# Adaptive FFN with a top-2 expert mixture: ordering of the shared gate-scaled buffer on the Vector engine, and weight readiness waits in the unrolled tail of the pipelined expert loop

A Trainium2 kernel in raw Bass, reviewed for correctness before it was run.

## The reference

~~~python
import numpy as np
import jax
import jax.numpy as jnp
def _softmax(x, axis=-1):
    return jax.nn.softmax(x, axis=axis)
def _gelu(x):
    return jax.nn.gelu(x, approximate=True)
def _silu(x):
    return jax.nn.silu(x)
def _sigmoid(x):
    return jax.nn.sigmoid(x)
def _layernorm(x, axis=-1, eps=1e-05):
    m = jnp.mean(x, axis=axis, keepdims=True)
    v = jnp.var(x, axis=axis, keepdims=True)
    return (x - m) / jnp.sqrt(v + eps)
def _scatter_add(tgt, idx, src, axis=0):
    return tgt.at[idx].add(src)
def _segment_sum(src, seg, n):
    return jax.ops.segment_sum(src, seg, n)
kernel_name = 'mk_adaln_ffn_d1_seqx_r8_3c47c7'
def setup_inputs(seed: int=0):
    np.random.seed(seed)
    _w = jnp.asarray
    def _rec_inputs():
        import jax
        import jax.numpy as jnp
        _rk = jax.random.key(seed)
        x = -0.0002928 + 1 * jax.random.normal(jax.random.fold_in(_rk, 1), (2, 512, 128), jnp.float32)
        _lenS = 512 - jax.random.randint(jax.random.fold_in(_rk, 7), (2,), 0, max(1, 512 // 4) + 1, jnp.int32)
        _lenS2 = 512 - jax.random.randint(jax.random.fold_in(_rk, 8), (2,), 0, max(1, 512 // 4) + 1, jnp.int32)
        cond_256 = -0.106481 + 1.03144 * jax.random.normal(jax.random.fold_in(_rk, 11), (2, 32), jnp.float32)
        return (x, cond_256)
    x, cond_256 = _rec_inputs()
    def _L0_cond_setup():
        import jax, jax.numpy as jnp
        import numpy as np
        TOP_K = 2
        EPS = 1e-06
        B, S, H, G, E, M = (2, 256, 128, 32, 8, 256)
        key = jax.random.key(seed)
        ks = jax.random.split(key, 16)
        s_h = 1.0 / np.sqrt(H)
        s_g = 1.0 / np.sqrt(G)
        s_m = 1.0 / np.sqrt(M)
        return {'x': jax.random.normal(ks[0], (B, S, H), jnp.float32), 'genre_embed': jax.random.normal(ks[1], (B, 1, G), jnp.float32), 'rms_w': jnp.ones((H,), jnp.float32), 'wg_W': jax.random.normal(ks[2], (H, E), jnp.float32) * s_h, 'wg_b': jnp.zeros((E,), jnp.float32), 'gg_W': jax.random.normal(ks[3], (G, E), jnp.float32) * s_g, 'gg_b': jnp.zeros((E,), jnp.float32), 'W1': jax.random.normal(ks[4], (E, H, M), jnp.float32) * s_h, 'b1': jnp.zeros((E, M), jnp.float32), 'W2': jax.random.normal(ks[5], (E, M, M), jnp.float32) * s_m, 'b2': jnp.zeros((E, M), jnp.float32), 'W3': jax.random.normal(ks[6], (E, M, H), jnp.float32) * s_m, 'b3': jnp.zeros((E, H), jnp.float32)}
    _L0_cond_all = _L0_cond_setup()
    _L0_cond_in = {k: v for k, v in _L0_cond_all.items() if k in ('rms_w', 'wg_W', 'wg_b', 'gg_W', 'gg_b', 'W1', 'b1', 'W2', 'b2', 'W3', 'b3')}
    del _L0_cond_all
    def _L0_ffn_setup():
        import jax, jax.numpy as jnp
        import numpy as np
        FEATURES = 128
        D_IN = 128
        def fp8_gemm_optimized(x, input_scale, kernel, kernel_scale):
            s_in = input_scale[0]
            s_k = kernel_scale[0]
            x_q = (x.astype(jnp.float32) / s_in).astype(jnp.float8_e4m3fn)
            k_q = (kernel.astype(jnp.float32) / s_k).astype(jnp.float8_e4m3fn)
            y = jnp.dot(x_q.astype(jnp.float32), k_q.astype(jnp.float32), preferred_element_type=jnp.float32)
            return y * (s_in * s_k)
        key = jax.random.key(seed)
        kx, kk, kb = jax.random.split(key, 3)
        x = jax.random.normal(kx, (4, 1024, D_IN), dtype=jnp.float32)
        limit = np.sqrt(6.0 / (D_IN + FEATURES)).astype(np.float32)
        kernel = jax.random.uniform(kk, (D_IN, FEATURES), dtype=jnp.float32, minval=-limit, maxval=limit).astype(jnp.bfloat16)
        input_scale = jnp.ones((1,), dtype=jnp.float32)
        kernel_scale = jnp.ones((1,), dtype=jnp.float32)
        bias = jnp.zeros((FEATURES,), dtype=jnp.bfloat16)
        return {'x': x, 'kernel': kernel, 'input_scale': input_scale, 'kernel_scale': kernel_scale, 'bias': bias}
    _L0_ffn_all = _L0_ffn_setup()
    _L0_ffn_in = {k: v for k, v in _L0_ffn_all.items() if k in ('kernel', 'input_scale', 'kernel_scale', 'bias')}
    del _L0_ffn_all
    return {'x': x, 'cond_256': cond_256, 'L0_cond_rms_w': _L0_cond_in['rms_w'], 'L0_cond_wg_W': _L0_cond_in['wg_W'], 'L0_cond_wg_b': _L0_cond_in['wg_b'], 'L0_cond_gg_W': _L0_cond_in['gg_W'], 'L0_cond_gg_b': _L0_cond_in['gg_b'], 'L0_cond_W1': _L0_cond_in['W1'], 'L0_cond_b1': _L0_cond_in['b1'], 'L0_cond_W2': _L0_cond_in['W2'], 'L0_cond_b2': _L0_cond_in['b2'], 'L0_cond_W3': _L0_cond_in['W3'], 'L0_cond_b3': _L0_cond_in['b3'], 'L0_ffn_kernel': _L0_ffn_in['kernel'], 'L0_ffn_input_scale': _L0_ffn_in['input_scale'], 'L0_ffn_kernel_scale': _L0_ffn_in['kernel_scale'], 'L0_ffn_bias': _L0_ffn_in['bias']}
def reference(x, cond_256, L0_cond_rms_w, L0_cond_wg_W, L0_cond_wg_b, L0_cond_gg_W, L0_cond_gg_b, L0_cond_W1, L0_cond_b1, L0_cond_W2, L0_cond_b2, L0_cond_W3, L0_cond_b3, L0_ffn_kernel, L0_ffn_input_scale, L0_ffn_kernel_scale, L0_ffn_bias):
    import jax
    import jax.numpy as jnp
    def _L0_cond_ref(x, genre_embed, rms_w, wg_W, wg_b, gg_W, gg_b, W1, b1, W2, b2, W3, b3):
        import jax, jax.numpy as jnp
        import numpy as np
        TOP_K = 2
        EPS = 1e-06
        E = W1.shape[0]
        var = jnp.mean(x * x, axis=-1, keepdims=True)
        xn = rms_w * (x * jax.lax.rsqrt(var + EPS))
        gate = xn @ wg_W + wg_b + (genre_embed @ gg_W + gg_b)
        gate_w = jax.nn.softmax(gate, axis=-1)
        topk_w, topk_i = jax.lax.top_k(gate_w, TOP_K)
        cw = jnp.sum(jax.nn.one_hot(topk_i, E, dtype=x.dtype) * topk_w[..., None], axis=-2)
        h1 = jax.nn.relu(jnp.einsum('bsh,ehm->bsem', x, W1) + b1)
        h2 = jax.nn.relu(jnp.einsum('bsem,emn->bsen', h1, W2) + b2)
        out_e = jnp.einsum('bsen,enh->bseh', h2, W3) + b3
        return jnp.einsum('bseh,bse->bsh', out_e, cw)
    def _L0_ffn_ref(x, kernel, input_scale, kernel_scale, bias):
        import jax, jax.numpy as jnp
        import numpy as np
        FEATURES = 128
        D_IN = 128
        def fp8_gemm_optimized(x, input_scale, kernel, kernel_scale):
            s_in = input_scale[0]
            s_k = kernel_scale[0]
            x_q = (x.astype(jnp.float32) / s_in).astype(jnp.float8_e4m3fn)
            k_q = (kernel.astype(jnp.float32) / s_k).astype(jnp.float8_e4m3fn)
            y = jnp.dot(x_q.astype(jnp.float32), k_q.astype(jnp.float32), preferred_element_type=jnp.float32)
            return y * (s_in * s_k)
        dtype = jnp.bfloat16
        x = x.astype(dtype)
        orig_shape = x.shape
        x2 = x.reshape(-1, x.shape[-1])
        y = fp8_gemm_optimized(x2, input_scale, kernel, kernel_scale)
        y = y.astype(dtype) + bias
        return y.reshape(orig_shape[:-1] + (FEATURES,))
    x = x + _L0_ffn_ref(_L0_cond_ref(x, cond_256[:, None, :], L0_cond_rms_w, L0_cond_wg_W, L0_cond_wg_b, L0_cond_gg_W, L0_cond_gg_b, L0_cond_W1, L0_cond_b1, L0_cond_W2, L0_cond_b2, L0_cond_W3, L0_cond_b3), L0_ffn_kernel, L0_ffn_input_scale, L0_ffn_kernel_scale, L0_ffn_bias)
    return x
_drawn_inputs = setup_inputs
def setup_inputs(seed=0):
    import zlib
    import numpy as np
    out = dict(_drawn_inputs(seed))
    spreads = {'L0_cond_rms_w': (1.0, 0.2),
     'L0_cond_wg_b': (0.0, 0.1),
     'L0_cond_gg_b': (0.0, 0.1),
     'L0_cond_b1': (0.0, 0.323),
     'L0_cond_b2': (0.0, 0.1),
     'L0_cond_b3': (0.0, 0.1),
     'L0_ffn_bias': (0.0, 0.1)}
    factors = {}
    for name, (base, spread) in spreads.items():
        noise = np.random.default_rng([zlib.crc32(name.encode()), seed]).standard_normal(out[name].shape)
        drawn = base * np.exp(spread * noise) if base else spread * noise
        out[name] = jnp.asarray(drawn.astype(out[name].dtype))
    for name, factor in factors.items():
        out[name] = (out[name] * factor).astype(out[name].dtype)
    return out
~~~

## The kernel before

This version failed with a data race:

~~~text
RaceCondition: Single-core race (core 0)
WRITE(h2_cw) without proper synchronization with prior op READ(h2_cw) which is DVE instruction #83, but this WRITE is only synchronized with DVE instructions through #82.
Prior Instruction I-699 : DVE TensorTensor wait:S[h2_hi_ready]>=3 out=[dt.float32r@h2_lo_set:[[2048, 128], [1, 1024]]] in=[dt.float32@h2_cw_set:[[1024, 128], [1, 1024]], dt.float32@h2_hi_set:[[2048, 128], [1, 1024]]] op=AluOpType.subtract  update:S[h2_lo_ready]++1
Current Instruction I-738 : DVE TensorTensor out=[dt.float32@h2_cw_set:[[1024, 128], [1, 1024]]] in=[dt.float32@h2_set+1024:[[2048, 128], [1, 1024]], dt.float32@cw_bc_set:R[DVE_tmp_747][[8192, 128], [0, 2], [1, 512]]] op=AluOpType.mult  update:S[h2_scaled]++1
~~~

~~~python
from contextlib import ExitStack
import concourse.bass as bass
from concourse import mybir
from concourse.alu_op_type import AluOpType as ALU
ACT = mybir.ActivationFunctionType
AX = mybir.AxisListType
F32 = mybir.dt.float32
F32R = mybir.dt.float32r
BF16 = mybir.dt.bfloat16
I32 = mybir.dt.int32
P = 128
WARM_UP = 6
EPS = 1e-6
EXPONENT_BITS = 0x7F800000
F8_LEAST_NORMAL = 2.0 ** -6
F8_ROUNDER = 1.5 * 2.0 ** 20
F8_LARGEST = 464.0
BF16_OVERFLOW = 7.319348e35
def adaln_ffn(nc, x, cond, rms_w, wg_W, wg_b, gg_W, gg_b, W1, b1, W2, b2, W3, b3,
              ffn_kernel, input_scale, kernel_scale, ffn_bias, out):
    B, S, H = x.shape
    E, _, M = W1.shape
    G = gg_W.shape[0]
    T = B * S // P
    HT = T // 2
    N = HT * P
    MT = M // P
    U = 2 * E
    PB = P // B
    assert (H, B, MT, N, G, E) == (P, 2, 2, 512, 32, 8)
    LOOP_FROM, LOOP_TURNS = 4, 2
    LOOP_END = LOOP_FROM + 4 * LOOP_TURNS
    x_tokens = x.rearrange("b (q t) h -> (b q) t h", t=T)
    out_tokens = out.rearrange("b (q t) h -> (b q) t h", t=T)
    TAIL = {U - 4: (E - 2, 0), U - 3: (E - 1, 0), U - 2: (E - 2, 1), U - 1: (E - 1, 1)}
    def place(u):
        expert, half = TAIL.get(u, (u // 2, u % 2))
        return expert, expert % 2, half, u % 2
    def loop_place(i, n):
        return i * 2 + n // 2, n // 2 % 2, n % 2, n % 2
    def wait(engine, sem, value):
        if not isinstance(value, int) or value > 0:
            engine.wait_ge(sem, value)
    with ExitStack() as ctx:
        def sb(name, shape, dt):
            return ctx.enter_context(nc.sbuf_tensor(name, shape, dt))
        def sem(name):
            return ctx.enter_context(nc.semaphore(name))
        x_tok = sb("x_tok", [P, T, H], F32)
        x_hi = sb("x_hi", [P, 2, N], F32R)
        x_lo = sb("x_lo", [P, 2, N], F32R)
        ident = sb("ident", [P, P], F32)
        w_raw = [sb("w1_raw", [P, 2, 1, M], F32), sb("w2_raw", [P, 2, MT, M], F32), sb("w3_raw", [P, 2, MT, H], F32)]
        w_hi = [sb("w1_hi", [P, 2, 1, M], F32R), sb("w2_hi", [P, 2, MT, M], F32R), sb("w3_hi", [P, 2, MT, H], F32R)]
        w_lo = [sb("w1_lo", [P, 2, 1, M], F32R), sb("w2_lo", [P, 2, MT, M], F32R), sb("w3_lo", [P, 2, MT, H], F32R)]
        bias_rows = sb("bias_rows", [2 * E * MT, P], F32)
        bias_cols = sb("bias_cols", [P, 2, E, MT], F32)
        bias_slot = sb("bias_slot", [P, 2, 2, MT], F32)
        b3_sb = sb("b3_sb", [E, H], F32)
        h1 = sb("h1", [P, 2, MT, N], F32)
        h1_hi = sb("h1_hi", [P, 2, MT, N], F32R)
        h1_lo = sb("h1_lo", [P, 2, MT, N], F32R)
        h2 = sb("h2", [P, 2, MT, N], F32)
        h2_cw = sb("h2_cw", [P, MT, N], F32)
        h2_hi = sb("h2_hi", [P, 2, MT, N], F32R)
        h2_lo = sb("h2_lo", [P, 2, MT, N], F32R)
        warm = sb("warm", [P, N], BF16)
        x_sq = sb("x_sq", [P, T, H], F32)
        sum_sq = sb("sum_sq", [P, T], F32)
        var_eps = sb("var_eps", [P, T], F32)
        minus_half = sb("minus_half", [P, T], F32)
        inv_rms = sb("inv_rms", [P, T], F32)
        rms_col = sb("rms_col", [P, 1], F32)
        wg_raw = sb("wg_raw", [P, E], F32)
        wg_scaled = sb("wg_scaled", [P, E], F32)
        wg_hi = sb("wg_hi", [P, E], F32R)
        wg_lo = sb("wg_lo", [P, E], F32R)
        condT = sb("condT", [G, B], F32)
        genre_lhs = sb("genre_lhs", [G + 2, P], F32)
        genre_rhs = sb("genre_rhs", [G + 2, E], F32)
        gate_bias = sb("gate_bias", [P, E], F32)
        order = sb("order", [P, T, E], F32)
        logits = sb("logits", [P, T, E], F32)
        shifted = sb("shifted", [P, T, E], F32)
        top = sb("top", [P, T], F32)
        prob = sb("prob", [P, T, E], F32)
        prob_sum = sb("prob_sum", [P, T], F32)
        prob_inv = sb("prob_inv", [P, T], F32)
        second = sb("second", [P, T], F32)
        ties = sb("ties", [P, T, E], F32)
        first_of = sb("first_of", [P, T], F32)
        chosen1 = sb("chosen1", [P, T, E], F32)
        chosen2 = sb("chosen2", [P, T, E], F32)
        rest = sb("rest", [P, T, E], F32)
        cw = sb("cw", [P, T, E], F32)
        cw_T = sb("cw_T", [E, T * P], F32)
        cw_row = sb("cw_row", [1, E, T * P], F32)
        cw_bc = sb("cw_bc", [P, E, T * P], F32)
        s_in = sb("s_in", [P, 1], F32)
        s_k = sb("s_k", [P, 1], F32)
        s_hi = sb("s_hi", [P, 2], F32R)
        s_lo = sb("s_lo", [P, 2], F32)
        inv = sb("inv", [P, 2], F32)
        inv_hi = sb("inv_hi", [P, 2], F32R)
        inv_rest = sb("inv_rest", [P, 2], F32)
        inv_err = sb("inv_err", [P, 2], F32)
        inv_lo = sb("inv_lo", [P, 2], F32)
        one = sb("one", [P, 2], F32)
        s_both = sb("s_both", [P, 1], F32)
        k_raw = sb("k_raw", [P, H], BF16)
        k_q = sb("k_q", [P, H], BF16)
        bias_bc = sb("bias_bc", [P, H], BF16)
        first_mix = sb("first_mix", [P, 2, N], F32)
        cond_out = sb("cond_out", [P, 2, N], BF16)
        zeros = sb("zeros", [P, H], BF16)
        q_a = sb("q_a", [P, 2, N], F32)
        q_v = sb("q_v", [P, 2, N], F32)
        q_m = sb("q_m", [P, 2, N], I32)
        q_r = sb("q_r", [P, 2, N], F32)
        q_s = sb("q_s", [P, 2, N], F32)
        cond_q = sb("cond_q", [P, 2, N], BF16)
        nan_q = sb("nan_q", [P, 2, N], BF16)
        k_nan = sb("k_nan", [P, H], BF16)
        y_bf = sb("y_bf", [P, 2, N], BF16)
        y_biased = sb("y_biased", [P, 2, N], BF16)
        y_out = sb("y_out", [P, 2, N], F32)
        def bank(name):
            return ctx.enter_context(nc.psum_tensor(name, [P, N], F32))
        acc = [bank("acc0"), bank("acc1")]
        z1 = [bank("z1_0"), bank("z1_1")]
        z2 = [bank("z2_0"), bank("z2_1")]
        misc = [bank("misc0"), bank("misc1")]
        x_loaded = [sem("x_loaded0"), sem("x_loaded1")]
        w_loaded = [[sem(f"w{l + 1}_loaded{p}") for p in range(2)] for l in range(3)]
        gate_w_loaded = sem("gate_w_loaded")
        genre_loaded = sem("genre_loaded")
        bias_loaded = sem("bias_loaded")
        b3_loaded = sem("b3_loaded")
        ffn_loaded = sem("ffn_loaded")
        ffn_bias_loaded = sem("ffn_bias_loaded")
        warm_ready = sem("warm_ready")
        zeroed = sem("zeroed")
        ident_ready = sem("ident_ready")
        consts_ready = sem("consts_ready")
        genre_lhs_ready = sem("genre_lhs_ready")
        xT_ready = sem("xT_ready")
        x_hi_ready = sem("x_hi_ready")
        x_lo_ready = sem("x_lo_ready")
        x_sq_ready = sem("x_sq_ready")
        var_ready = sem("var_ready")
        inv_rms_ready = sem("inv_rms_ready")
        wg_split = sem("wg_split")
        gate_bias_ps = sem("gate_bias_ps")
        gate_bias_ready = sem("gate_bias_ready")
        bias_cols_ps = sem("bias_cols_ps")
        logits_ps = sem("logits_ps")
        shifted_ready = sem("shifted_ready")
        prob_ready = sem("prob_ready")
        cw_ready = sem("cw_ready")
        cwT_ps = sem("cwT_ps")
        cwT_ready = sem("cwT_ready")
        cw_row_loaded = sem("cw_row_loaded")
        cw_bc_ready = sem("cw_bc_ready")
        w_hi_ready = [sem(f"w{l + 1}_hi_ready") for l in range(3)]
        w_lo_ready = [sem(f"w{l + 1}_lo_ready") for l in range(3)]
        bias_slot_ready = sem("bias_slot_ready")
        z1_ready = sem("z1_ready")
        z2_ready = sem("z2_ready")
        l3_done = sem("l3_done")
        h1_ready = sem("h1_ready")
        h1_hi_ready = sem("h1_hi_ready")
        h1_lo_ready = sem("h1_lo_ready")
        h2_ready = sem("h2_ready")
        h2_scaled = sem("h2_scaled")
        h2_hi_ready = sem("h2_hi_ready")
        h2_lo_ready = sem("h2_lo_ready")
        last_lo_ready = sem("last_lo_ready")
        dve_chain = sem("dve_chain")
        k_q_ready = sem("k_q_ready")
        first_mixed = sem("first_mixed")
        scales_ready = sem("scales_ready")
        cond_ready, qa_ready, qv_ready, qm_ready, qr_ready, qs_ready, cond_q_ready = (
            sem(n) for n in ("cond_ready", "qa_ready", "qv_ready", "qm_ready", "qr_ready", "qs_ready", "cond_q_ready"))
        piece_chain = [sem("piece_chain0"), sem("piece_chain1")]
        QUOTIENT, ROUNDED = 3, 7
        nan_ready = [sem("nan_ready0"), sem("nan_ready1")]
        y_ps = [sem("y_ps0"), sem("y_ps1")]
        y_bf_ready = [sem("y_bf_ready0"), sem("y_bf_ready1")]
        y_out_ready = [sem("y_out_ready0"), sem("y_out_ready1")]
        stored = sem("stored")
        PIECES = ((0, 0, N), (1, 0, N // 2), (1, N // 2, N))
        OUT_ORDER = ((0, 0, N, 1), (1, 0, N // 2, 1), (1, N // 2, N, 2))
        y_bank = {(0, 0): misc[0], (1, 0): misc[1], (1, N // 2): z1[0]}
        block = ctx.enter_context(nc.Block())
        @block.sync
        def _(sp):
            def load_weights(l, expert, slot):
                W = (W1, W2, W3)[l]
                src = W[expert:expert + 1, :, :] if isinstance(expert, int) else W[bass.ds(expert, 1), :, :]
                sp.dma_start(w_raw[l][:, slot, :, :], src.rearrange("e (k p) n -> p (e k) n", p=P))\
                    .then_inc(w_loaded[l][slot], 16)
            sp.dma_start(x_tok[:, 0:HT, :], x_tokens[:, 0:HT, :]).then_inc(x_loaded[0], 16)
            load_weights(0, 0, 0)
            sp.dma_start(x_tok[:, HT:T, :], x_tokens[:, HT:T, :]).then_inc(x_loaded[1], 16)
            sp.dma_start(bias_rows[0:E * MT, :], b1.rearrange("e (m p) -> (e m) p", p=P)).then_inc(bias_loaded, 16)
            sp.dma_start(bias_rows[E * MT:2 * E * MT, :], b2.rearrange("e (m p) -> (e m) p", p=P)).then_inc(bias_loaded, 16)
            load_weights(1, 0, 0)
            load_weights(0, 1, 1)
            load_weights(2, 0, 0)
            load_weights(1, 1, 1)
            load_weights(2, 1, 1)
            with sp.Fori(0, (E - 2) // 2) as i:
                for slot in range(2):
                    for l in (0, 1, 2):
                        sp.wait_ge(w_lo_ready[l], i * 2 + (slot + 1))
                        load_weights(l, i * 2 + (2 + slot), slot)
            for h, c0, c1, n in OUT_ORDER:
                t0, t1 = h * HT + c0 // P, h * HT + c1 // P
                sp.wait_ge(y_out_ready[h], n)
                sp.dma_start(out_tokens[:, t0:t1, :], y_out[:, h, c0:c1].rearrange("p (t f) -> p t f", f=H))\
                    .then_inc(stored, 16)
            sp.wait_ge(stored, 16 * len(PIECES))
        @block.gpsimd
        def _(pool):
            pool.memset(ident[:, :], 0.0).then_inc(zeroed, 1)
            pool.wait_ge(zeroed, 1)
            pool.affine_select(out=ident[:, :], in_=ident[:, :], compare_op=ALU.not_equal, fill=1.0, base=0,
                               pattern=[[-1, P]], channel_multiplier=1).then_inc(ident_ready, 1)
            pool.memset(genre_lhs[:, :], 1.0).then_inc(consts_ready, 1)
            pool.memset(minus_half[:, :], -0.5).then_inc(consts_ready, 1)
            for e in range(E):
                pool.memset(order[:, :, e:e + 1], float(E - e)).then_inc(consts_ready, 1)
            pool.dma_start(condT[:, :], cond.rearrange("b g -> g b"), allow_slow_non_contiguous=True).then_inc(genre_loaded, 16)
            pool.dma_start(genre_rhs[0:G, :], gg_W).then_inc(genre_loaded, 16)
            pool.dma_start(genre_rhs[G:G + 1, :], wg_b.rearrange("(o e) -> o e", o=1)).then_inc(genre_loaded, 16)
            pool.dma_start(genre_rhs[G + 1:G + 2, :], gg_b.rearrange("(o e) -> o e", o=1)).then_inc(genre_loaded, 16)
            def low_part(l, expert, slot):
                pool.wait_ge(w_hi_ready[l], expert + 1)
                pool.tensor_tensor(w_lo[l][:, slot, :, :], w_raw[l][:, slot, :, :],
                                   w_hi[l][:, slot, :, :].bitcast(F32), ALU.subtract).then_inc(w_lo_ready[l], 1)
            low_part(0, 0, 0)
            pool.wait_ge(x_loaded[1], 16)
            part = x_tok[:, HT:T, :]
            pool.tensor_tensor(x_sq[:, HT:T, :], part, part, ALU.mult).then_inc(x_sq_ready, 1)
            low_part(1, 0, 0)
            pool.wait_ge(consts_ready, 2)
            pool.wait_ge(var_ready, 1)
            pool.tensor_tensor(inv_rms[:, :], var_eps[:, :], minus_half[:, :], ALU.pow).then_inc(inv_rms_ready, 1)
            low_part(0, 1, 1)
            pool.dma_start(b3_sb[:, :], b3).then_inc(b3_loaded, 16)
            pool.dma_start(k_raw[:, :], ffn_kernel).then_inc(ffn_loaded, 16)
            pool.dma_start(s_in[:, :], input_scale.partition_broadcast(P)).then_inc(ffn_loaded, 16)
            pool.dma_start(s_k[:, :], kernel_scale.partition_broadcast(P)).then_inc(ffn_loaded, 16)
            pool.dma_start(bias_bc[:, :], ffn_bias.partition_broadcast(P)).then_inc(ffn_bias_loaded, 16)
            low_part(1, 1, 1)
            low_part(0, 2, 0)
            low_part(2, 0, 0)
            pool.wait_ge(cwT_ready, 2)
            pool.dma_start(cw_row[0:1, :, :], cw_T[:, :]).then_inc(cw_row_loaded, 16)
            low_part(1, 2, 0)
            pool.wait_ge(cw_row_loaded, 16)
            pool.partition_broadcast(cw_bc[:, 1, :], cw_row[0:1, 1, :], P).then_inc(cw_bc_ready, 1)
            pool.partition_broadcast(cw_bc[:, 0, :], cw_row[0:1, 0, :], P).then_inc(cw_bc_ready, 1)
            pool.partition_broadcast(cw_bc[:, 2, :], cw_row[0:1, 2, :], P).then_inc(cw_bc_ready, 1)
            low_part(0, 3, 1)
            low_part(2, 1, 1)
            pool.partition_broadcast(cw_bc[:, 3, :], cw_row[0:1, 3, :], P).then_inc(cw_bc_ready, 1)
            low_part(1, 3, 1)
            for e in range(4, E):
                pool.partition_broadcast(cw_bc[:, e, :], cw_row[0:1, e, :], P).then_inc(cw_bc_ready, 1)
            with pool.Fori(0, LOOP_TURNS) as i:
                for s in range(LOOP_FROM, LOOP_FROM + 4):
                    k, slot = i * 2 + s // 2, s // 2 % 2
                    if s % 2 == 0:
                        low_part(0, k + 2, slot)
                        low_part(2, k, slot)
                    else:
                        low_part(1, k + 2, slot)
            low_part(2, E - 2, 0)
            low_part(2, E - 1, 1)
            pool.wait_ge(qr_ready, 1)
            pool.tensor_tensor(q_s[:, 0, :], q_v[:, 0, :], q_r[:, 0, :], ALU.add).then_inc(qs_ready, 1)
            pool.wait_ge(qs_ready, 1)
            pool.tensor_tensor(cond_q[:, 0, :], q_s[:, 0, :], q_r[:, 0, :], ALU.subtract).then_inc(cond_q_ready, 1)
        @block.scalar
        def _(act):
            act.dma_start(wg_raw[:, :], wg_W).then_inc(gate_w_loaded, 16)
            act.dma_start(rms_col[:, :], rms_w.rearrange("(p o) -> p o", o=1)).then_inc(gate_w_loaded, 16)
            def high_part(l, expert, nth, slot):
                act.wait_ge(w_loaded[l][slot], nth * 16)
                if not isinstance(expert, int) or expert >= 2:
                    used, per_expert = ((z1_ready, 2 * MT), (z2_ready, 2 * MT), (l3_done, 2))[l]
                    act.wait_ge(used, (expert - 1) * per_expert)
                act.activation(w_hi[l][:, slot, :, :], w_raw[l][:, slot, :, :], ACT.Copy).then_inc(w_hi_ready[l], 1)
            def relu1(u, bias_count, at):
                _, w_slot, _, slot = at
                act.wait_ge(bias_slot_ready, bias_count)
                wait(act, h1_lo_ready, u - 1)
                for m in range(MT):
                    act.wait_ge(z1_ready, u * 2 + (m + 1))
                    act.activation(h1[:, slot, m, :], z1[m][:, :], ACT.Relu, bias=bias_slot[:, w_slot, 0, m:m + 1])\
                        .then_inc(h1_ready, 1)
                act.wait_ge(h1_ready, u * 2 + 2)
                wait(act, z2_ready, u * 2 - 2)
                act.activation(h1_hi[:, slot, :, :], h1[:, slot, :, :], ACT.Copy).then_inc(h1_hi_ready, 1)
            def relu2(u, at):
                _, w_slot, _, slot = at
                if isinstance(u, int) and u < 4:
                    wait(act, h2_lo_ready, u - 1)
                else:
                    act.wait_ge(h2_scaled, u - 3)
                for m in range(MT):
                    act.wait_ge(z2_ready, u * 2 + (m + 1))
                    act.activation(h2[:, slot, m, :], z2[m][:, :], ACT.Relu, bias=bias_slot[:, w_slot, 1, m:m + 1])\
                        .then_inc(h2_ready, 1)
            high_part(0, 0, 1, 0)
            for h in range(2):
                act.wait_ge(xT_ready, h + 1)
                act.activation(x_hi[:, h, :], misc[h][:, :], ACT.Copy).then_inc(x_hi_ready, 1)
            high_part(1, 0, 1, 0)
            relu1(0, 1, place(0))
            high_part(0, 1, 1, 1)
            act.wait_ge(shifted_ready, 1)
            act.activation(prob[:, :, :], shifted[:, :, :], ACT.Exp).then_inc(prob_ready, 1)
            relu1(1, 1, place(1))
            high_part(1, 1, 1, 1)
            relu2(0, place(0))
            high_part(0, 2, 2, 0)
            high_part(2, 0, 1, 0)
            act.wait_ge(cwT_ps, 2)
            act.activation(cw_T[:, N:2 * N], acc[1][0:E, :], ACT.Copy).then_inc(cwT_ready, 1)
            for s in range(1, LOOP_FROM):
                relu1(s + 1, (s + 1) // 2 + 1, place(s + 1))
                relu2(s, place(s))
                if s % 2 == 0:
                    high_part(0, s // 2 + 2, 2, s // 2 % 2)
                    high_part(2, s // 2, 1, s // 2 % 2)
                else:
                    high_part(1, s // 2 + 2, 2, s // 2 % 2)
            with act.Fori(0, LOOP_TURNS) as i:
                for s in range(LOOP_FROM, LOOP_FROM + 4):
                    relu1(i * 4 + (s + 1), i * 2 + ((s + 1) // 2 + 1), loop_place(i, s + 1))
                    relu2(i * 4 + s, loop_place(i, s))
                    k, slot = i * 2 + s // 2, s // 2 % 2
                    if s % 2 == 0:
                        high_part(0, k + 2, i + ((s // 2 + 2) // 2 + 1), slot)
                        high_part(2, k, i + (s // 2 // 2 + 1), slot)
                    else:
                        high_part(1, k + 2, i + ((s // 2 + 2) // 2 + 1), slot)
            for s in range(LOOP_END, U):
                if s + 1 < U:
                    relu1(s + 1, E, place(s + 1))
                relu2(s, place(s))
                if s in (U - 4, U - 2):
                    expert = E - 2 + (s - (U - 4)) // 2
                    high_part(2, expert, expert // 2 + 1, expert % 2)
            def nan_marks(h, c0, c1, n):
                act.wait_ge(qv_ready if h == 0 else piece_chain[n - 1], 1 if h == 0 else QUOTIENT)
                act.activation(nan_q[:, h, c0:c1], q_v[:, h, c0:c1], ACT.Copy, scale=BF16_OVERFLOW).then_inc(nan_ready[h], 1)
            act.wait_ge(cond_ready, 1)
            act.activation(q_a[:, 0, :], cond_out[:, 0, :], ACT.Copy, scale=inv_lo[:, 0:1]).then_inc(qa_ready, 1)
            for h, c0, c1, n in OUT_ORDER:
                nan_marks(h, c0, c1, n)
            for h, c0, c1, n in OUT_ORDER:
                act.wait_ge(y_ps[h], n)
                act.activation(y_bf[:, h, c0:c1], y_bank[h, c0][:, 0:c1 - c0], ACT.Copy, scale=s_both[:, 0:1])\
                    .then_inc(y_bf_ready[h], 1)
        @block.vector
        def _(dve):
            count = [0]
            def link(instruction):
                count[0] += 1
                instruction.then_inc(dve_chain, 1)
                dve.wait_ge(dve_chain, count[0])
            def per_token(v):
                return v[:, :].unsqueeze(2).to_broadcast([P, T, E])
            def x_low(h):
                dve.wait_ge(x_hi_ready, h + 1)
                dve.tensor_tensor(x_lo[:, h, :], misc[h][:, :], x_hi[:, h, :].bitcast(F32), ALU.subtract)\
                    .then_inc(x_lo_ready, 1)
            dve.memset(warm[:, :], 0.0).then_inc(warm_ready, 1)
            dve.memset(zeros[:, :], 0.0).then_inc(warm_ready, 1)
            dve.memset(one[:, :], 1.0).then_inc(warm_ready, 1)
            dve.wait_ge(x_loaded[0], 16)
            link(dve.tensor_tensor(x_sq[:, 0:HT, :], x_tok[:, 0:HT, :], x_tok[:, 0:HT, :], ALU.mult))
            x_low(0)
            dve.reduce_sum(sum_sq[:, 0:HT], x_sq[:, 0:HT, :], AX.X).then_inc(x_sq_ready, 1)
            dve.wait_ge(gate_w_loaded, 32)
            link(dve.tensor_scalar(wg_scaled[:, :], wg_raw[:, :], rms_col[:, 0:1], None, ALU.mult))
            link(dve.tensor_copy(wg_hi[:, :], wg_scaled[:, :]))
            dve.tensor_tensor(wg_lo[:, :], wg_scaled[:, :], wg_hi[:, :].bitcast(F32), ALU.subtract).then_inc(wg_split, 1)
            x_low(1)
            dve.wait_ge(bias_cols_ps, 1)
            link(dve.tensor_copy(bias_cols[:, :, :, :].rearrange("p l e m -> p (l e m)"), z2[0][:, 0:2 * E * MT]))
            def load_bias_slot(expert, slot):
                src = bias_cols[:, :, expert:expert + 1, :] if isinstance(expert, int) else bias_cols[:, :, bass.ds(expert, 1), :]
                dve.tensor_scalar(bias_slot[:, slot, :, :], src.rearrange("p l o m -> p l (o m)"), 1.0, None, ALU.mult)\
                    .then_inc(bias_slot_ready, 1)
            load_bias_slot(0, 0)
            dve.wait_ge(x_sq_ready, 2)
            link(dve.reduce_sum(sum_sq[:, HT:T], x_sq[:, HT:T, :], AX.X))
            dve.tensor_scalar(var_eps[:, :], sum_sq[:, :], 1.0 / H, EPS, ALU.mult, ALU.add).then_inc(var_ready, 1)
            dve.wait_ge(consts_ready, 2)
            dve.wait_ge(genre_loaded, 64)
            for b in range(B):
                dve.tensor_copy(genre_lhs[0:G, b * PB:(b + 1) * PB], condT[:, b:b + 1].to_broadcast([G, PB]))\
                    .then_inc(genre_lhs_ready, 1)
            load_bias_slot(1, 1)
            def h1_low(u, at):
                slot = at[3]
                dve.wait_ge(h1_hi_ready, u + 1)
                dve.tensor_tensor(h1_lo[:, slot, :, :], h1[:, slot, :, :], h1_hi[:, slot, :, :].bitcast(F32),
                                  ALU.subtract).then_inc(h1_lo_ready, 1)
            dve.wait_ge(gate_bias_ps, 1)
            dve.tensor_copy(gate_bias[:, :], z2[1][:, 0:E]).then_inc(gate_bias_ready, 1)
            dve.wait_ge(inv_rms_ready, 1)
            dve.wait_ge(logits_ps, 1)
            link(dve.tensor_tensor(logits[:, :, :], acc[0][:, 0:T * E].rearrange("p (t e) -> p t e", e=E),
                                   per_token(inv_rms), ALU.mult))
            dve.wait_ge(gate_bias_ready, 1)
            link(dve.tensor_tensor(logits[:, :, :], logits[:, :, :],
                                   gate_bias[:, :].unsqueeze(1).to_broadcast([P, T, E]), ALU.add))
            link(dve.reduce_max(top[:, :], logits[:, :, :], AX.X))
            dve.tensor_tensor(shifted[:, :, :], logits[:, :, :], per_token(top), ALU.subtract).then_inc(shifted_ready, 1)
            dve.wait_ge(consts_ready, 2 + E)
            def choose(of, largest, chosen):
                link(dve.tensor_tensor(ties[:, :, :], of[:, :, :], per_token(largest), ALU.is_equal))
                link(dve.tensor_tensor(ties[:, :, :], ties[:, :, :], order[:, :, :], ALU.mult))
                link(dve.reduce_max(first_of[:, :], ties[:, :, :], AX.X))
                link(dve.tensor_tensor(chosen[:, :, :], ties[:, :, :], per_token(first_of), ALU.is_equal))
            choose(logits, top, chosen1)
            h1_low(0, place(0))
            link(dve.scalar_tensor_tensor(rest[:, :, :], chosen1[:, :, :], -3.0e38, logits[:, :, :], ALU.mult, ALU.add))
            link(dve.reduce_max(second[:, :], rest[:, :, :], AX.X))
            choose(rest, second, chosen2)
            link(dve.tensor_tensor(chosen1[:, :, :], chosen1[:, :, :], chosen2[:, :, :], ALU.add))
            dve.wait_ge(prob_ready, 1)
            link(dve.reduce_sum(prob_sum[:, :], prob[:, :, :], AX.X))
            dve.tensor_tensor(cw[:, :, :], prob[:, :, :], chosen1[:, :, :], ALU.mult)
            link(dve.reciprocal(prob_inv[:, :], prob_sum[:, :]))
            dve.tensor_tensor(cw[:, :, :], cw[:, :, :], per_token(prob_inv), ALU.mult).then_inc(cw_ready, 1)
            h1_low(1, place(1))
            dve.wait_ge(cwT_ps, 1)
            dve.tensor_copy(cw_T[:, 0:N], acc[0][0:E, :]).then_inc(cwT_ready, 1)
            def split_h2(u, at):
                expert, _, half, slot = at
                src = h2[:, slot, :, :]
                dve.wait_ge(h2_ready, u * 2 + 2)
                if not isinstance(expert, int) or expert > 0:
                    dve.wait_ge(cw_bc_ready, 1 if isinstance(expert, int) and expert == 1 else expert + 1)
                    which = slice(expert, expert + 1) if isinstance(expert, int) else bass.ds(expert, 1)
                    mix = cw_bc[:, which, half * N:(half + 1) * N].to_broadcast([P, MT, N])
                    dve.tensor_tensor(h2_cw[:, :, :], h2[:, slot, :, :], mix, ALU.mult).then_inc(h2_scaled, 1)
                    dve.wait_ge(h2_scaled, u - 1)
                    dve.wait_ge(l3_done, u - 1)
                    src = h2_cw[:, :, :]
                dve.tensor_copy(h2_hi[:, slot, :, :], src).then_inc(h2_hi_ready, 1)
                dve.wait_ge(h2_hi_ready, u + 1)
                dve.tensor_tensor(h2_lo[:, slot, :, :], src, h2_hi[:, slot, :, :].bitcast(F32),
                                  ALU.subtract).then_inc(h2_lo_ready, 1)
            def mix_first(h):
                dve.wait_ge(l3_done, h + 1)
                dve.wait_ge(cw_bc_ready, 2)
                dve.tensor_tensor(first_mix[:, h, :], misc[h][:, :], cw_bc[:, 0, h * N:(h + 1) * N], ALU.mult)\
                    .then_inc(first_mixed, 1)
            h1_low(2, place(2))
            split_h2(0, place(0))
            dve.wait_ge(ffn_loaded, 48)
            dve.wait_ge(warm_ready, 3)
            for c, s in enumerate((s_in, s_k)):
                col = slice(c, c + 1)
                dve.tensor_copy(s_hi[:, col], s[:, :])
                link(dve.reciprocal(inv[:, col], s[:, :]))
                dve.tensor_tensor(s_lo[:, col], s[:, :], s_hi[:, col].bitcast(F32), ALU.subtract)
                link(dve.tensor_copy(inv_hi[:, col], inv[:, col]))
                link(dve.tensor_tensor(inv_rest[:, col], inv[:, col], inv_hi[:, col].bitcast(F32), ALU.subtract))
                for n, (a, b) in enumerate(((s_hi, inv_hi), (s_hi, inv_rest), (s_lo, inv_hi), (s_lo, inv_rest))):
                    a_part = a[:, col].bitcast(F32) if a is s_hi else a[:, col]
                    b_part = b[:, col].bitcast(F32) if b is inv_hi else b[:, col]
                    before = one if n == 0 else inv_err
                    link(dve.scalar_tensor_tensor(inv_err[:, col], a_part, b_part, before[:, col], ALU.mult,
                                                  ALU.subtract if n == 0 else ALU.add))
                link(dve.tensor_tensor(inv_err[:, col], inv_err[:, col], inv[:, col], ALU.mult))
                link(dve.tensor_tensor(inv_lo[:, col], inv_rest[:, col], inv_err[:, col], ALU.subtract))
            dve.tensor_tensor(s_both[:, :], s_in[:, :], s_k[:, :], ALU.mult).then_inc(scales_ready, 1)
            def low_quotient(a, v_lo, c):
                return dve.tensor_scalar(v_lo, a, inv_lo[:, c:c + 1], None, ALU.mult)
            def quotient(a, v_lo, v, c):
                return dve.scalar_tensor_tensor(v, a, inv_hi[:, c:c + 1].bitcast(F32), v_lo, ALU.mult, ALU.add)
            def exponent(v, m):
                return dve.tensor_scalar(m, v.bitcast(I32), EXPONENT_BITS, None, ALU.bitwise_and)
            def rounder(m, r):
                return dve.tensor_scalar(r, m.bitcast(F32), F8_LEAST_NORMAL, F8_ROUNDER, ALU.max, ALU.mult)
            k_a, k_v, k_m, k_r, k_s = (a[:, 0, 0:H] for a in (q_a, q_v, q_m, q_r, q_s))
            link(low_quotient(k_raw[:, :], k_a, 1))
            link(quotient(k_raw[:, :], k_a, k_v, 1))
            dve.tensor_scalar(k_nan[:, :], k_v, BF16_OVERFLOW, None, ALU.mult)
            link(exponent(k_v, k_m))
            link(rounder(k_m, k_r))
            link(dve.tensor_tensor(k_s, k_v, k_r, ALU.add))
            dve.tensor_tensor(k_s, k_s, k_r, ALU.subtract)
            link(dve.tensor_scalar(k_nan[:, :], k_nan[:, :], 0.0, None, ALU.mult))
            dve.tensor_tensor(k_q[:, :], k_s, k_nan[:, :], ALU.add).then_inc(k_q_ready, 1)
            def biases_due(k, slot):
                dve.wait_ge(h2_ready, k * 4)
                load_bias_slot(k + 1, slot)
            biases_due(1, 0)
            h1_low(3, place(3))
            split_h2(1, place(1))
            h1_low(4, place(4))
            split_h2(2, place(2))
            mix_first(0)
            with dve.Fori(0, LOOP_TURNS) as i:
                for s in range(LOOP_FROM, LOOP_FROM + 4):
                    if s % 2 == 0:
                        biases_due(i * 2 + s // 2, (s // 2 + 1) % 2)
                    h1_low(i * 4 + (s + 1), loop_place(i, s + 1))
                    split_h2(i * 4 + (s - 1), loop_place(i, s - 1))
            biases_due(E - 2, 1)
            for s in range(LOOP_END, U):
                if s + 1 < U:
                    h1_low(s + 1, place(s + 1))
                split_h2(s - 1, place(s - 1))
                if s == LOOP_END:
                    mix_first(1)
            u = U - 1
            expert, _, half, slot = place(u)
            dve.wait_ge(l3_done, u - 1)
            for m in range(MT):
                dve.wait_ge(h2_ready, u * 2 + m + 1)
                dve.tensor_tensor(h2_cw[:, m, :], h2[:, slot, m, :], cw_bc[:, expert, half * N:(half + 1) * N],
                                  ALU.mult).then_inc(h2_scaled, 1)
                dve.wait_ge(h2_scaled, u - 1 + m)
                dve.tensor_copy(h2_hi[:, slot, m, :], h2_cw[:, m, :]).then_inc(h2_hi_ready, 1)
                dve.wait_ge(h2_hi_ready, u + 1 + m)
                dve.tensor_tensor(h2_lo[:, slot, m, :], h2_cw[:, m, :], h2_hi[:, slot, m, :].bitcast(F32),
                                  ALU.subtract).then_inc(last_lo_ready, 1)
            def mixture(h, c0, c1):
                return dve.tensor_tensor(cond_out[:, h, c0:c1], acc[h][:, c0:c1], first_mix[:, h, c0:c1], ALU.add)
            ends = PIECES[1:]
            done = [0] * len(ends)
            def by_turns(stage, extra=None):
                for n, (_, c0, c1) in enumerate(ends):
                    if done[n]:
                        dve.wait_ge(piece_chain[n], done[n])
                    stage(slice(c0, c1)).then_inc(piece_chain[n], 1)
                    done[n] += 1
            dve.wait_ge(l3_done, U - 2)
            dve.wait_ge(first_mixed, 2)
            mixture(0, 0, N).then_inc(cond_ready, 1)
            dve.wait_ge(l3_done, U)
            by_turns(lambda c: mixture(1, c.start, c.stop))
            dve.wait_ge(scales_ready, 1)
            dve.wait_ge(cond_ready, 1)
            dve.wait_ge(qa_ready, 1)
            quotient(cond_out[:, 0, :], q_a[:, 0, :], q_v[:, 0, :], 0).then_inc(qv_ready, 1)
            by_turns(lambda c: low_quotient(cond_out[:, 1, c], q_a[:, 1, c], 0))
            dve.wait_ge(qv_ready, 1)
            exponent(q_v[:, 0, :], q_m[:, 0, :]).then_inc(qm_ready, 1)
            by_turns(lambda c: quotient(cond_out[:, 1, c], q_a[:, 1, c], q_v[:, 1, c], 0))
            dve.wait_ge(qm_ready, 1)
            rounder(q_m[:, 0, :], q_r[:, 0, :]).then_inc(qr_ready, 1)
            by_turns(lambda c: exponent(q_v[:, 1, c], q_m[:, 1, c]))
            by_turns(lambda c: rounder(q_m[:, 1, c], q_r[:, 1, c]))
            by_turns(lambda c: dve.tensor_tensor(q_s[:, 1, c], q_v[:, 1, c], q_r[:, 1, c], ALU.add))
            by_turns(lambda c: dve.tensor_tensor(cond_q[:, 1, c], q_s[:, 1, c], q_r[:, 1, c], ALU.subtract))
            dve.wait_ge(ffn_bias_loaded, 16)
            for h, c0, c1, n in OUT_ORDER:
                nt = (c1 - c0) // P
                t0 = h * HT + c0 // P
                dve.wait_ge(y_bf_ready[h], n)
                link(dve.tensor_tensor(y_biased[:, h, c0:c1].rearrange("p (t f) -> p t f", f=H),
                                       y_bf[:, h, c0:c1].rearrange("p (t f) -> p t f", f=H),
                                       bias_bc[:, :].unsqueeze(1).to_broadcast([P, nt, H]), ALU.add))
                dve.tensor_tensor(y_out[:, h, c0:c1], y_biased[:, h, c0:c1],
                                  x_tok[:, t0:t0 + nt, :].rearrange("p t f -> p (t f)"), ALU.add)\
                    .then_inc(y_out_ready[h], 1)
        @block.tensor
        def _(pe):
            pe.wait_ge(warm_ready, 1)
            for _ in range(WARM_UP):
                pe.matmul(z1[1][:, :], warm[:, 0:P], warm[:, :], start=True, stop=True)
            pe.wait_ge(ident_ready, 1)
            def transpose_x(h):
                pe.wait_ge(x_loaded[h], 16)
                for c in range(HT):
                    last = pe.transpose(misc[h][:, c * P:(c + 1) * P], x_tok[:, h * HT + c, :], ident[:, :])
                last.then_inc(xT_ready, 1)
            def products(bank, parts, start, stop):
                n, passes = 0, 3 * len(parts)
                for wh, wl, mh, ml in parts:
                    for a, b in ((wh, mh), (wh, ml), (wl, mh)):
                        last = pe.matmul(bank, a, b, start=start and n == 0, stop=stop and n == passes - 1)
                        n += 1
                return last
            def layer1(u, at, new_expert):
                expert, w_slot, half, _ = at
                if new_expert:
                    pe.wait_ge(w_lo_ready[0], expert + 1)
                for m in range(MT):
                    wait(pe, h1_ready, u * 2 + (m - 1))
                    cols = slice(m * P, (m + 1) * P)
                    products(z1[m][:, :], [(w_hi[0][:, w_slot, 0, cols], w_lo[0][:, w_slot, 0, cols],
                                            x_hi[:, half, :], x_lo[:, half, :])], True, True).then_inc(z1_ready, 1)
            def layer2(u, at, new_expert):
                expert, w_slot, _, slot = at
                if new_expert:
                    pe.wait_ge(w_lo_ready[1], expert + 1)
                pe.wait_ge(h1_lo_ready, u + 1)
                for m in range(MT):
                    wait(pe, h2_ready, u * 2 + (m - 1))
                    cols = slice(m * P, (m + 1) * P)
                    products(z2[m][:, :], [(w_hi[1][:, w_slot, k, cols], w_lo[1][:, w_slot, k, cols],
                                            h1_hi[:, slot, k, :], h1_lo[:, slot, k, :]) for k in range(MT)],
                             True, True).then_inc(z2_ready, 1)
            def layer3(u, at, new_expert, stop=False):
                expert, w_slot, half, slot = at
                first = isinstance(expert, int) and expert == 0
                if new_expert:
                    pe.wait_ge(w_lo_ready[2], expert + 1)
                pe.wait_ge(h2_lo_ready, u + 1)
                products((misc if first else acc)[half][:, :],
                         [(w_hi[2][:, w_slot, k, :], w_lo[2][:, w_slot, k, :],
                           h2_hi[:, slot, k, :], h2_lo[:, slot, k, :]) for k in range(MT)],
                         first, first or stop).then_inc(l3_done, 1)
            transpose_x(0)
            transpose_x(1)
            pe.wait_ge(bias_loaded, 32)
            nb = 2 * E * MT
            pe.transpose(z2[0][:, 0:nb], bias_rows[:, :], ident[0:nb, 0:nb]).then_inc(bias_cols_ps, 1)
            pe.wait_ge(x_lo_ready, 1)
            layer1(0, place(0), True)
            pe.wait_ge(wg_split, 1)
            pe.wait_ge(x_lo_ready, 2)
            for c in range(T):
                hi = x_hi[:, c // HT, (c % HT) * P:(c % HT + 1) * P]
                lo = x_lo[:, c // HT, (c % HT) * P:(c % HT + 1) * P]
                for n, (a, b) in enumerate(((hi, wg_hi), (hi, wg_lo), (lo, wg_hi))):
                    last = pe.matmul(acc[0][:, c * E:(c + 1) * E], a, b[:, :], start=n == 0, stop=n == 2)
            last.then_inc(logits_ps, 1)
            pe.wait_ge(genre_lhs_ready, 2)
            pe.matmul(z2[1][:, 0:E], genre_lhs[:, :], genre_rhs[:, :], start=True, stop=True).then_inc(gate_bias_ps, 1)
            layer1(1, place(1), False)
            pe.wait_ge(bias_slot_ready, 1)
            pe.wait_ge(gate_bias_ready, 1)
            layer2(0, place(0), True)
            layer1(2, place(2), True)
            layer2(1, place(1), False)
            pe.wait_ge(cw_ready, 1)
            for h in range(2):
                for c in range(HT):
                    last = pe.transpose(acc[h][0:E, c * P:(c + 1) * P], cw[:, h * HT + c, :], ident[:, :])
                last.then_inc(cwT_ps, 1)
            for s in range(2, LOOP_FROM):
                layer1(s + 1, place(s + 1), s % 2 == 1)
                layer2(s, place(s), s % 2 == 0)
                layer3(s - 2, place(s - 2), s % 2 == 0)
            pe.wait_ge(b3_loaded, 16)
            pe.wait_ge(cwT_ready, 2)
            for h in range(2):
                pe.matmul(acc[h][:, :], b3_sb[:, :], cw_T[:, h * N:(h + 1) * N], start=True, stop=False)
            with pe.Fori(0, LOOP_TURNS) as i:
                for s in range(LOOP_FROM, LOOP_FROM + 4):
                    layer1(i * 4 + (s + 1), loop_place(i, s + 1), s % 2 == 1)
                    layer2(i * 4 + s, loop_place(i, s), s % 2 == 0)
                    layer3(i * 4 + (s - 2), loop_place(i, s - 2), s % 2 == 0)
            for s in range(LOOP_END, U):
                if s + 1 < U:
                    layer1(s + 1, place(s + 1), s == LOOP_END)
                layer2(s, place(s), s in (LOOP_END, LOOP_END + 1))
                layer3(s - 2, place(s - 2), s in (LOOP_END + 2, LOOP_END + 3), stop=place(s - 2)[0] == E - 1)
            layer3(U - 2, place(U - 2), False)
            _, w_slot, half, slot = place(U - 1)
            for k in range(MT):
                pe.wait_ge(last_lo_ready, k + 1)
                last = products(acc[half][:, :], [(w_hi[2][:, w_slot, k, :], w_lo[2][:, w_slot, k, :],
                                                   h2_hi[:, slot, k, :], h2_lo[:, slot, k, :])], False, k == MT - 1)
            last.then_inc(l3_done, 1)
            pe.wait_ge(k_q_ready, 1)
            pe.wait_ge(first_mixed, 2)
            pe.wait_ge(warm_ready, 2)
            for h, c0, c1, n in OUT_ORDER:
                pe.wait_ge(cond_q_ready if h == 0 else piece_chain[n - 1], 1 if h == 0 else ROUNDED)
                pe.wait_ge(nan_ready[h], n)
                bank = y_bank[h, c0]
                for c in range((c1 - c0) // P):
                    cols = slice(c0 + c * P, c0 + (c + 1) * P)
                    pe.matmul(bank[:, c * P:(c + 1) * P], cond_q[:, h, cols], k_q[:, :], start=True, stop=False)
                    last = pe.matmul(bank[:, c * P:(c + 1) * P], nan_q[:, h, cols], zeros[:, :], start=False, stop=True)
                last.then_inc(y_ps[h], 1)
INPUTS = ["x", "cond_256", "L0_cond_rms_w", "L0_cond_wg_W", "L0_cond_wg_b", "L0_cond_gg_W", "L0_cond_gg_b",
          "L0_cond_W1", "L0_cond_b1", "L0_cond_W2", "L0_cond_b2", "L0_cond_W3", "L0_cond_b3",
          "L0_ffn_kernel", "L0_ffn_input_scale", "L0_ffn_kernel_scale", "L0_ffn_bias"]
def kernel(**inputs):
    import numpy as np
    import concourse.bacc as bacc
    from concourse.bass_utils import run_bass_kernel_spmd
    nc = bacc.Bacc("TRN2", target_bir_lowering=False, num_devices=1)
    arrays, args = {}, []
    for name in INPUTS:
        a = np.ascontiguousarray(inputs[name])
        arrays[f"in_{name}_dram"] = a
        args.append(nc.dram_tensor(f"in_{name}_dram", a.shape, mybir.dt.from_np(a.dtype), kind="ExternalInput").ap())
    args.append(nc.dram_tensor("out_0_dram", inputs["x"].shape, F32, kind="ExternalOutput").ap())
    adaln_ffn(nc, *args)
    r = run_bass_kernel_spmd(nc, [arrays], core_ids=[0])
    return r.results[0]["out_0_dram"]
~~~

## The change

The kernel runs eight experts over two token halves as a software pipeline of 16 units on five engines, with hand-written semaphores, then an fp8-style projection and a residual add. The change makes every new write of the single `h2_cw` buffer wait on `h2_lo_ready` until the previous unit's low-part subtraction has finished reading it, in the pipelined units and in the split last unit. It also makes the Tensor engine wait for expert 5's third-layer low weights where that expert is first used, just after the dynamic loop.

~~~diff
--- before.py
+++ after.py
@@ -449,8 +449,9 @@
                 if not isinstance(expert, int) or expert > 0:
                     dve.wait_ge(cw_bc_ready, 1 if isinstance(expert, int) and expert == 1 else expert + 1)
                     which = slice(expert, expert + 1) if isinstance(expert, int) else bass.ds(expert, 1)
                     mix = cw_bc[:, which, half * N:(half + 1) * N].to_broadcast([P, MT, N])
+                    dve.wait_ge(h2_lo_ready, u)
                     dve.tensor_tensor(h2_cw[:, :, :], h2[:, slot, :, :], mix, ALU.mult).then_inc(h2_scaled, 1)
                     dve.wait_ge(h2_scaled, u - 1)
                     dve.wait_ge(l3_done, u - 1)
                     src = h2_cw[:, :, :]
@@ -525,8 +526,9 @@
                     mix_first(1)
             u = U - 1
             expert, _, half, slot = place(u)
             dve.wait_ge(l3_done, u - 1)
+            dve.wait_ge(h2_lo_ready, u)
             for m in range(MT):
                 dve.wait_ge(h2_ready, u * 2 + m + 1)
                 dve.tensor_tensor(h2_cw[:, m, :], h2[:, slot, m, :], cw_bc[:, expert, half * N:(half + 1) * N],
                                   ALU.mult).then_inc(h2_scaled, 1)
@@ -667,9 +669,9 @@
             for s in range(LOOP_END, U):
                 if s + 1 < U:
                     layer1(s + 1, place(s + 1), s == LOOP_END)
                 layer2(s, place(s), s in (LOOP_END, LOOP_END + 1))
-                layer3(s - 2, place(s - 2), s in (LOOP_END + 2, LOOP_END + 3), stop=place(s - 2)[0] == E - 1)
+                layer3(s - 2, place(s - 2), s in (LOOP_END, LOOP_END + 2, LOOP_END + 3), stop=place(s - 2)[0] == E - 1)
             layer3(U - 2, place(U - 2), False)
             _, w_slot, half, slot = place(U - 1)
             for k in range(MT):
                 pe.wait_ge(last_lo_ready, k + 1)
~~~

## The check

The check is the build for the chip, then a run in the instruction-level simulator with its race detector on. The run must end, and the outputs must be finite and agree with the reference within bounds. The ways it can end:

A. it passes
B. a data race: two accesses to the same memory (SBUF, PSUM or DRAM) that nothing orders, a PSUM bank conflict among them
C. a semaphore race: a wait that different increments can meet, or an increment or clear that is not ordered with a wait and can change what the wait sees
D. deadlock or hang: instructions wait on each other for ever, whether the build finds the cycle, the simulator stops, or the run times out
E. NaN or inf turns up in an output or on the way
F. wrong values: finite, but they differ from the reference by more than the check allows
G. a read of memory that was never written or still holds another tile's data, or an access out of bounds
H. the build refuses the kernel: no space, an operand or instruction that the hardware rules do not allow, or a check of the builder such as low-precision accumulation
I. the chip stops the program with an error

## The review, before the run

Sizes are U=16, E=8 and MT=2, and the dynamic loops cover steps 4 to 11. Units 12 to 15 are (6,0), (7,0), (6,1), (7,1).

**`h2_cw`, the reported race.**
- Only DVE writes and reads it. Units 0 and 1 belong to expert 0 and skip it, so unit 2 writes first and unit 3 is the first reuse, which matches the report.
- `dve.wait_ge(h2_lo_ready, u)` needs u increments, and splits 0..u-1 give exactly u. The wait looks only at earlier DVE work, so it cannot deadlock.
- The last unit waits for 15, and splits 0..14 supply 15. Its `h2_scaled` waits are 14 and 15, against 13 increments from units 2..14 plus one per m. Its `h2_hi_ready` waits are 16 and 17, also exact.

**Third-layer weights.**
- `layer3(s - 2)` meets new experts at s=4, 6, 8, 10 (experts 1 to 4), then s=12 (5), 14 (6) and 15 (7). The tuple now holds all three tail steps.
- At s=12 the wait is `w_lo_ready[2] >= 6`. Pool's `low_part(2,5)` supplies it after ACT's `high_part(2,5)`, which waits `l3_done >= 8`. PE passes that at step 9, so there is no cycle.
- This wait also orders Pool's read of expert 5 before ACT's overwrite for expert 7, which waits `l3_done >= 12`.
- `layer1` and `layer2` wait at each first use: expert 6 at steps 11 and 12, expert 7 at 12 and 13.

**Other reused buffers.**
- `h2`: from unit 4, relu2 waits `h2_scaled >= u-3`. Unit u-2 produces count u-3, and it is the last reader of that slot.
- `h2_hi`, `h2_lo`: `l3_done >= u-1` means unit u-2 is consumed. The last unit waits 14.
- `h1`, `h1_hi`, `h1_lo`: `h1_lo_ready >= u-1` and `z2_ready >= 2u-2` cover unit u-2.
- `z1`, `z2`: PE waits 2u+m-1 on `h1_ready` or `h2_ready`, which is exactly the previous reader of bank m.
- `bias_slot`: `biases_due(k)` waits `h2_ready >= 4k`, after the old expert's last relu2. ACT's expected counts reach 8, and eight loads occur.
- `w_raw`: SP loads expert e only after `w_lo_ready[l] >= e-1`. The DMA counts in `nth` match the third and fourth loads of layers 1 and 2 in the loop, and the fourth load for experts 6 and 7 of layer 3 in the tail.

**Accumulators.** The b3 matmul opens `acc[h]` after `cwT_ready >= 2`. `acc[0]` closes at unit 13 and is read after `l3_done >= 14`. `acc[1]` closes at unit 15 and is read after 16. By then PE writes only the other bank or none of the two.

**Ending.**
- Each half-1 piece gets seven `piece_chain` increments: the quotient is third and the rounded value seventh, matching `QUOTIENT, ROUNDED = 3, 7`.
- The early `k_*` views alias `q_*[:, 0, 0:H]`. ACT's write follows `cond_ready`, and Pool's follows `qr_ready`, both after the DVE instructions that used the views.
- `misc` is reused after `first_mixed >= 2`. `z1[0]` is reused after PE's `h1_lo_ready >= 16`, which implies ACT has read it.
- Each output column group starts and finishes before the next one's start. A start clears bits over the bank but leaves finished data, as the Trainium skill's PSUM page states.
- Three stores give `stored` 48.

**Semaphores with several sources.** `x_sq_ready` and `cwT_ready` have two producing engines, and each is waited only at its full count. The rest have one in-order producer or wait for a DMA total. `cw_bc_ready` counts expert 1 first and then 0; waits of 1, 2 and e+1 respect that order.

**Numerics.** Split products keep near-fp32 accuracy. Expert 0 is scaled after its matmul, and its b3 term comes through `cw_T`. The bf16 and fp8 roundings follow the reference, and `nan_q` times zeros adds zero for ordinary values.

The least trusted place is the loop tail and ending, which the earlier run never reached. Every wait there has an exact producer.

A 84%, B 6%, C 2%, D 3%, E 1%, F 3%, G 0.5%, H 0.5%, I 0%.

Forecast: A

## The result

The version passed the check.

## Why

**The scaled buffer `h2_cw`.** The earlier run decides this place. Its report names unit 2's subtraction, which waits `S[h2_hi_ready]>=3`, that is u + 1 with u = 2. The racing write's instruction reads slot 1 of `h2`, and reads `cw_bc` at a register-held offset. That is unit 3, the first `split_h2` inside the dynamic loop.

In that version `dve.wait_ge(l3_done, u - 1)` stood after the multiply. Even placed before it, that wait covers only units 0 to u - 2. The new `dve.wait_ge(h2_lo_ready, u)` stands before the multiply and requires the subtractions of units 0 to u - 1.

A bound of u - 1 would leave unit 2's read open when unit 3 writes, which is the reported race. A bound of u + 1 would wait for an increment that the same DVE stream issues later, and it would hang. Neither was run.

**The split last unit.** `dve.wait_ge(l3_done, u - 1)` is 14 here and covers units 0 to 13. Unit 14's read of `h2_cw` directly precedes the last unit's code. The added wait for 15 orders it, and splits 0 to 14 supply exactly 15. The last unit itself signals `last_lo_ready`, so a bound of 16 could never be met. Neither that bound nor the last unit without the added wait was run.

**Expert 5's third-layer weights.** `layer3(s - 2)` at s = 12 handles unit 10, the first unit of expert 5. The old tuple held only s = 14 and s = 15, so this call skipped its weight wait.

The other weight waits at s = 12 do not cover it.
- `layer1` waits for `w_lo_ready[0]` to reach 8. Pool's loop issues `low_part(0, k + 2, slot)` just before `low_part(2, k, slot)`, so the count of 8 can arrive before expert 5's low weights exist.
- `layer2` waits for `w_lo_ready[1]` to reach 7, which Pool supplies earlier still.

With `LOOP_END` in the tuple, PE waits for `w_lo_ready[2]` to reach 6. Pool supplies that once `high_part(2, 5)` has run on ACT. ACT waits for `l3_done` to reach 8, and PE reaches 8 at step 9, before this wait, so no cycle closes. By this trace the old tuple leaves a race, but it was not run in isolation: the earlier run stopped at unit 3.

**Reuse across the pipeline.** `relu2` waits `act.wait_ge(h2_scaled, u - 3)` from unit 4 on. Unit u - 2 uses the same slot and makes that count, and its multiply is the only reader of the slot. `h2_hi` and `h2_lo` are protected by `l3_done` at u - 1, which means unit u - 2 has been consumed.

**The ending.** `acc[0]` closes at unit 13 and is read after `l3_done` reaches 14. `acc[1]` closes at unit 15 and is read after 16. PE is then writing the other bank or none of the two.

**Rounding.** Adding 1.5·2^20 times the value's power of two leaves an fp32 step of 2^(e-3), which is three mantissa bits. The floor `F8_LEAST_NORMAL` gives a step of 2^-9, the spacing of e4m3 subnormals.

**Not settled.** No run leaves out one of the three edits alone. The overflow path through `nan_q` with values large enough to become NaN was not run, because the passing check demands finite outputs.

## On a chip

The pass shows ordering and numbers in the simulator's model only; no chip run is shown. The Trainium skill's ScalarE page measures `exp` off by up to 165 ULP on silicon for inputs in [1, 2), and computes up to 187 ULP from the tables over [-10, 10]; the inputs here are at most 0. An error of that kind touches the mixture weights but not the choice of experts, since the code calls `choose(logits, top, chosen1)` on the logits.

## The review in hindsight

The review was right. What decided it was counting both sides of the new waits: "splits 0..u-1 give exactly u" for `h2_lo_ready`, and 15 against splits 0 to 14 for the last unit. It also followed the new `w_lo_ready[2]` wait back through Pool and ACT to PE's step 9, which closed the deadlock question for that wait.

There are weaknesses. "The bf16 and fp8 roundings follow the reference" was stated without working it. The constants `F8_ROUNDER` and `F8_LEAST_NORMAL` would have let it show the step size in a line.

The review also confirmed that the new third-layer wait is satisfiable, but did not show that no other wait at s = 12 covered those weights. That comparison explains why the edit matters.

## What to carry to other kernels

When compute instructions read and write one buffer in consecutive pipeline units, a wait or an explicit drain before each new write must cover every reader in the unit just before, even when reader and writer are on one engine. The earlier run's race was between two Vector instructions. After adding such a wait, count the increments issued before it in the same stream, since a bound above that count hangs when no other stream increments the semaphore. Where a loop is continued by unrolled tail steps, list the first use of each weight set and check that every one has its own readiness wait.
